# A change to a kernel

A Trainium2 kernel in raw Bass. Each change is traced through the code before it is run; then its result is given, and at the end why.

## The reference

~~~python
import numpy as np
import jax
import jax.numpy as jnp
def _softmax(x, axis=-1):
    return jax.nn.softmax(x, axis=axis)
def _gelu(x):
    return jax.nn.gelu(x, approximate=True)
def _silu(x):
    return jax.nn.silu(x)
def _sigmoid(x):
    return jax.nn.sigmoid(x)
def _layernorm(x, axis=-1, eps=1e-05):
    m = jnp.mean(x, axis=axis, keepdims=True)
    v = jnp.var(x, axis=axis, keepdims=True)
    return (x - m) / jnp.sqrt(v + eps)
def _scatter_add(tgt, idx, src, axis=0):
    return tgt.at[idx].add(src)
def _segment_sum(src, seg, n):
    return jax.ops.segment_sum(src, seg, n)
kernel_name = 'mk_adj_ffn_d1_adj_r2_e6e06a'
def setup_inputs(seed: int=0):
    np.random.seed(seed)
    _w = jnp.asarray
    def _rec_inputs():
        import jax
        import jax.numpy as jnp
        _gk = jax.random.key(seed)
        x = -0.0002928 + 1 * jax.random.normal(jax.random.fold_in(_gk, 1), (128, 64, 128), jnp.float32)
        _a = jax.random.bernoulli(jax.random.fold_in(_gk, 2), 0.125, (128, 64, 64))
        _a = jnp.logical_or(_a, jnp.swapaxes(_a, -1, -2))
        _a = jnp.logical_or(_a, jnp.eye(64, dtype=bool))
        _af = _a.astype(jnp.float32)
        _af = _af * jax.random.uniform(jax.random.fold_in(_gk, 3), (128, 64, 64), jnp.float32, 0.05, 1)
        adj = _af
        return (x, adj)
    x, adj = _rec_inputs()
    def _L0_gnn_setup():
        import jax, jax.numpy as jnp
        import numpy as np
        B, N, D, H = (8, 1024, 128, 512)
        RMS_EPS = 1e-06
        def _rmsnorm(h, w, eps=RMS_EPS):
            var = jnp.mean(jnp.square(h), axis=-1, keepdims=True)
            return h * jax.lax.rsqrt(var + eps) * w
        key = jax.random.key(seed)
        ks = jax.random.split(key, 5)
        x = jax.random.normal(ks[0], (B, N, D), dtype=jnp.float32)
        adjacency = jax.random.uniform(ks[1], (B, N, N), dtype=jnp.float32)
        epsilon = jnp.zeros((), dtype=jnp.float32)
        W1 = jax.random.normal(ks[2], (D, H), dtype=jnp.float32) * (1.0 / np.sqrt(D))
        b1 = jnp.zeros((H,), dtype=jnp.float32)
        rms_weight = jnp.ones((H,), dtype=jnp.float32)
        W2 = jax.random.normal(ks[3], (H, D), dtype=jnp.float32) * (1.0 / np.sqrt(H))
        b2 = jnp.zeros((D,), dtype=jnp.float32)
        return {'x': x, 'adjacency': adjacency, 'epsilon': epsilon, 'W1': W1, 'b1': b1, 'rms_weight': rms_weight, 'W2': W2, 'b2': b2}
    _L0_gnn_all = _L0_gnn_setup()
    _L0_gnn_in = {k: v for k, v in _L0_gnn_all.items() if k in ('epsilon', 'W1', 'b1', 'rms_weight', 'W2', 'b2')}
    del _L0_gnn_all
    def _L0_ffn_setup():
        import jax, jax.numpy as jnp
        import numpy as np
        TOP_K = 2
        key = jax.random.key(seed)
        ks = jax.random.split(key, 4)
        B, L, D, H, E = (8, 2048, 128, 512, 8)
        s = 0.02
        return {'x': jax.random.normal(ks[0], (B, L, D), jnp.float32), 'Wg': jax.random.normal(ks[1], (D, E), jnp.float32) * s, 'bg': jnp.zeros((E,), jnp.float32), 'W1': jax.random.normal(ks[2], (E, D, H), jnp.float32) * s, 'b1': jnp.zeros((E, H), jnp.float32), 'W2': jax.random.normal(ks[3], (E, H, D), jnp.float32) * s, 'b2': jnp.zeros((E, D), jnp.float32)}
    _L0_ffn_all = _L0_ffn_setup()
    _L0_ffn_in = {k: v for k, v in _L0_ffn_all.items() if k in ('Wg', 'bg', 'W1', 'b1', 'W2', 'b2')}
    del _L0_ffn_all
    return {'x': x, 'adj': adj, 'L0_gnn_epsilon': _L0_gnn_in['epsilon'], 'L0_gnn_W1': _L0_gnn_in['W1'], 'L0_gnn_b1': _L0_gnn_in['b1'], 'L0_gnn_rms_weight': _L0_gnn_in['rms_weight'], 'L0_gnn_W2': _L0_gnn_in['W2'], 'L0_gnn_b2': _L0_gnn_in['b2'], 'L0_ffn_Wg': _L0_ffn_in['Wg'], 'L0_ffn_bg': _L0_ffn_in['bg'], 'L0_ffn_W1': _L0_ffn_in['W1'], 'L0_ffn_b1': _L0_ffn_in['b1'], 'L0_ffn_W2': _L0_ffn_in['W2'], 'L0_ffn_b2': _L0_ffn_in['b2']}
def reference(x, adj, L0_gnn_epsilon, L0_gnn_W1, L0_gnn_b1, L0_gnn_rms_weight, L0_gnn_W2, L0_gnn_b2, L0_ffn_Wg, L0_ffn_bg, L0_ffn_W1, L0_ffn_b1, L0_ffn_W2, L0_ffn_b2):
    import jax
    import jax.numpy as jnp
    def _L0_gnn_ref(x, adjacency, epsilon, W1, b1, rms_weight, W2, b2):
        import jax, jax.numpy as jnp
        import numpy as np
        B, N, D, H = (8, 1024, 128, 512)
        RMS_EPS = 1e-06
        def _rmsnorm(h, w, eps=RMS_EPS):
            var = jnp.mean(jnp.square(h), axis=-1, keepdims=True)
            return h * jax.lax.rsqrt(var + eps) * w
        neighbor_sum = jnp.einsum('bnm,bmd->bnd', adjacency, x)
        agg = epsilon * x + neighbor_sum
        h = jnp.einsum('bnd,dh->bnh', agg, W1) + b1
        h = jax.nn.silu(_rmsnorm(h, rms_weight))
        out = jnp.einsum('bnh,hd->bnd', h, W2) + b2
        return out
    def _L0_ffn_ref(x, Wg, bg, W1, b1, W2, b2):
        import jax, jax.numpy as jnp
        import numpy as np
        TOP_K = 2
        B, L, D = x.shape
        E = W1.shape[0]
        xf = x.reshape(-1, D)
        gate_logits = xf @ Wg + bg
        top_w, top_i = jax.lax.top_k(gate_logits, TOP_K)
        top_w = jax.nn.softmax(top_w, axis=-1)
        w_dense = jnp.sum(jax.nn.one_hot(top_i, E, dtype=xf.dtype) * top_w[..., None], axis=1)
        out = jnp.zeros_like(xf)
        for e in range(E):
            h = jax.nn.gelu(xf @ W1[e] + b1[e], approximate=False)
            out = out + w_dense[:, e:e + 1] * (h @ W2[e] + b2[e])
        return out.reshape(B, L, D)
    x = x + _L0_gnn_ref(_layernorm(x, axis=-1), adj, L0_gnn_epsilon, L0_gnn_W1, L0_gnn_b1, L0_gnn_rms_weight, L0_gnn_W2, L0_gnn_b2)
    x = x + _L0_ffn_ref(_layernorm(x, axis=-1), L0_ffn_Wg, L0_ffn_bg, L0_ffn_W1, L0_ffn_b1, L0_ffn_W2, L0_ffn_b2)
    return x
_drawn_inputs = setup_inputs
def setup_inputs(seed=0):
    import zlib
    import numpy as np
    out = dict(_drawn_inputs(seed))
    spreads = {'L0_gnn_b1': (0.0, 0.295),
     'L0_gnn_rms_weight': (1.0, 0.2),
     'L0_gnn_b2': (0.0, 0.1),
     'L0_ffn_bg': (0.0, 0.1),
     'L0_ffn_b1': (0.0, 0.566),
     'L0_ffn_b2': (0.0, 0.1)}
    factors = {}
    for name, (base, spread) in spreads.items():
        noise = np.random.default_rng([zlib.crc32(name.encode()), seed]).standard_normal(out[name].shape)
        drawn = base * np.exp(spread * noise) if base else spread * noise
        out[name] = jnp.asarray(drawn.astype(out[name].dtype))
    for name, factor in factors.items():
        out[name] = (out[name] * factor).astype(out[name].dtype)
    return out
~~~

## The kernel

This version passes the check below. Parts that the changes do not touch are left out, as marked.

~~~python
from contextlib import ExitStack
import numpy as np
import concourse.bass as bass
from concourse import mybir
F32 = mybir.dt.float32
BF16 = mybir.dt.bfloat16
I32 = mybir.dt.int32
U32 = mybir.dt.uint32
ALU = mybir.AluOpType
ACT = mybir.ActivationFunctionType
AX = mybir.AxisListType
P = 128
JT = 4
GROUP = JT * P
SLOTS = 128
TOP_K = 2
RING = 16
BLOCKS = 4
LN_EPS = 1e-5
RMS_EPS = 1e-6
EARLY_GROUPS = 12
STATS_FROM = 5
TOKEN, WEIGHT, MEAN, RSTD, X2 = 0, 1, 3, 4, 5
WID = X2 + P
class Chain:
    def __init__(self, engine, sem):
        self.engine, self.sem, self.n = engine, sem, 0
    def link(self, instruction):
        self.n += 1
        instruction.then_inc(self.sem, 1)
        self.engine.wait_ge(self.sem, self.n)
def moe_gnn(nc, x, x_t, adj_t, epsilon, g_w1, g_b1, vectors, g_w2, g_b2, f_wg, f_bg, f_w1, f_w2, f_b2, out):
    T, D = out.shape
    H = g_w1.shape[1]
    E = f_wg.shape[1]
    NODES = 64
    C = H // P
    G = T // GROUP
    KE = TOP_K * E
    ZW = P + E
    PAY = X2 + ZW
    REGION = T + SLOTS
    DUMMY = E * REGION
    TILES = (T + E * (SLOTS - 1)) // SLOTS
    NT = TOP_K * TILES
    EARLY = (EARLY_GROUPS * GROUP - E * (SLOTS - 1)) // SLOTS
    BLOCK = 2 * C * P + C + P
    OB1, OB2, OW2 = C * P, C * P + C, C * P + C + P
    NV = vectors.shape[0]
    GRW, GB2, FB1 = 0, C, C + 1
    XT_RING, ADJ_RING = 4, 8
    AHEAD = 4
    assert EARLY >= RING + KE and D == P and C == 4 and G > 8 and SLOTS == P
    with ExitStack() as ctx:
        def sb(name, shape, dt=F32):
            return ctx.enter_context(nc.sbuf_tensor(name, shape, dt))
        def sem(name):
            return ctx.enter_context(nc.semaphore(name))
        rows = [nc.dram_tensor(f"dispatched_rows{k}", (DUMMY + SLOTS, WID), F32).ap() for k in range(TOP_K)]
        ident = sb("ident", [P, P])
        eps_ident = sb("eps_ident", [P, P])
        ones = sb("ones", [P, P])
        minus_ones = sb("minus_ones", [P, P])
        ones_bf = sb("ones_bf", [P, P], BF16)
        before = sb("before", [P, P], BF16)
        table_warm = sb("table_warm", [P, 1])
        neg_half = sb("neg_half", [P, 3 * JT])
        expert_no = sb("expert_no", [P, E])
        tile_no = sb("tile_no", [P, 1])
        region_base = sb("region_base", [P, KE])
        pad_rows = sb("pad_rows", [P, WID])
        eps_col = sb("eps_col", [P, 1])
        bg_all = sb("bg_all", [P, E])
# ... lines 74 to 82 left out
        experts = sb("experts", [P, E * BLOCK])
        block_w = sb("block_w", [P, BLOCKS, OW2])
        spare = block_w[:].rearrange("p b w -> p (b w)")
        w1g = spare[:, 0:H]
        b1_row = spare[0:1, H:2 * H]
        w1b_t, w2_t = (spare[:, i * H:(i + 1) * H].rearrange("p (c d) -> p c d", c=C) for i in (3, 4))
        xs = sb("xs", [P, G * JT, P])
        xs_t = sb("xs_t", [P, XT_RING, GROUP])
        adj_in = sb("adj_in", [P, ADJ_RING, JT, NODES])
# ... lines 92 to 106 left out
        payload = sb("payload", [P, G * JT, PAY])
# ... lines 108 to 116 left out
        row_cand = sb("row_cand", [P, JT, KE])
        row_f = sb("row_f", [P, JT * TOP_K])
        row_idx = sb("row_idx", [P, G, JT * TOP_K], I32)
        region_end = sb("region_end", [P, KE], I32)
        count_i = sb("count_i", [P, KE], I32)
        tiles_i = sb("tiles_i", [P, KE], I32)
        tiles_f = sb("tiles_f", [P, KE])
        zeros_e = sb("zeros_e", [P, E])
        tiles_cum = sb("tiles_cum", [P, KE])
        taken_cum = sb("taken_cum", [P, E])
        taken = sb("taken", [P, E])
        taken_step = sb("taken_step", [P, E])
        first_row = sb("first_row", [P, TOP_K])
        skip = sb("skip", [P, KE])
        passed = sb("passed", [P, KE])
        skipped = sb("skipped", [P, KE])
        tile_expert = sb("tile_expert", [P, TOP_K])
        tile_row = sb("tile_row", [P, TOP_K])
        over = sb("over", [P, TOP_K])
        early_expert = sb("early_expert", [P, 1], I32)
        early_row = sb("early_row", [P, 1], I32)
        expert_tab = sb("expert_tab", [P, TOP_K], I32)
        row_tab = sb("row_tab", [P, TOP_K], I32)
        slot_rows = sb("slot_rows", [P, RING, WID])
        slot_n = sb("slot_n", [P, AHEAD + 1, P])
        slot_t = sb("slot_t", [P, 2, SLOTS])
        gelu_t = sb("gelu_t", [P, 2, C, SLOTS])
        y_bias = sb("y_bias", [P, 2, P])
        y_out = sb("y_out", [P, RING, P])
        ps = ctx.enter_context(nc.psum_tensor("ps", [P, 8, 512], F32))
        H_BANKS, X2_BANK, AGG_BANK, QR_BANK, SM_BANK = 3, 3, 5, 6, 7
        MS, PR, TO = 0, 64, 192
        LAST_GATE, LAST_RANKS, LAST_FIRSTS = 9, 9, 11
        SECONDS_FROM = 3
        SECONDS_LEFT = 3 * (G + 1 - SECONDS_FROM)
        TURN_BANK, Y_BANK, FH_BANKS = 5, X2_BANK, 3
        x_loaded = [sem(f"x_loaded{g}") for g in range(G)]
        adj_loaded = [sem(f"adj_loaded{g}") for g in range(G)]
        xt_loaded = [sem(f"xt_loaded{g}") for g in range(G)]
        w1_loaded = sem("w1_loaded")
        b1_loaded = sem("b1_loaded")
        eps_loaded = sem("eps_loaded")
# ... lines 159 to 201 left out
        ends_ready = sem("ends_ready")
        padded = sem("padded")
        early_table_ready = sem("early_table_ready")
        tables_ready = sem("tables_ready")
        slots_loaded = [sem(f"slots_loaded{r}") for r in range(RING)]
        slots_normed = sem("slots_normed")
        slots_turned = sem("slots_turned")
        slots_copied = sem("slots_copied")
        block_ready = sem("block_ready")
        fh_done = sem("fh_done")
        gelu_ready = sem("gelu_ready")
        y_done = sem("y_done")
        y_chain = sem("y_chain")
        y_ready = sem("y_ready")
        added = [sem(f"added{r}") for r in range(RING)]
        def q_bank(g):
            return 1 if g == 1 else QR_BANK
        def live(g):
            return 0 <= g < G
        def after(engine, semaphore, value):
            if value >= 1:
                engine.wait_ge(semaphore, value)
        def cols(g):
            return slice(g * JT, (g + 1) * JT)
        def mean_sq_of(g):
            return powers_in[:, g - 1, 0, :] if g else mean_sq0[:]
        def rrms_of(g, j):
            return powers[:, g - 1, 0, j:j + 1] if g else rrms0[:, j:j + 1]
        def expert_of(engine, i):
            if i < EARLY:
                place = early_expert[i:i + 1, 0:1]
            elif i < TILES:
                place = expert_tab[i - EARLY:i - EARLY + 1, 0:1]
            else:
                place = expert_tab[i - TILES:i - TILES + 1, 1:2]
            return engine.value_load(place, min_val=0, max_val=(E - 1) * BLOCK)
        def row_of(engine, i):
            if i < EARLY:
                place = early_row[i:i + 1, 0:1]
            elif i < TILES:
                place = row_tab[i - EARLY:i - EARLY + 1, 0:1]
            else:
                place = row_tab[i - TILES:i - TILES + 1, 1:2]
            return engine.value_load(place, min_val=0, max_val=DUMMY)
        block = ctx.enter_context(nc.Block())
        @block.sync
        def _(sp):
            def load_x(g):
                sp.dma_start(xs[:, cols(g), :], x[:, cols(g), :]).then_inc(x_loaded[g], 16)
            def load_adj(g):
                sp.dma_start(adj_in[:, g % ADJ_RING, :, :], adj_t[:, cols(g), :]).then_inc(adj_loaded[g], 16)
            def load_xt(g):
                sp.dma_start(xs_t[:, g % XT_RING, :],
                             x_t[:, g * GROUP:(g + 1) * GROUP]).then_inc(xt_loaded[g], 16)
            load_x(0)
            load_adj(0)
            sp.wait_ge(x_loaded[0], 16)
            for g in range(1, G):
                load_x(g)
# ... lines 261 to 264 left out
            for e in range(E):
                blk = experts[:, e * BLOCK:(e + 1) * BLOCK]
                sp.dma_start(blk[:, 0:H], f_w1[e]).then_inc(experts_loaded, 16)
                sp.dma_start(blk[:, OW2:BLOCK].rearrange("p (c d) -> p c d", c=C),
                             f_w2[e].rearrange("(c p) d -> p c d", p=P)).then_inc(experts_loaded, 16)
                sp.dma_start(blk[:, OB2:OB2 + P],
                             f_b2[e:e + 1, :].to_broadcast([P, P])).then_inc(experts_loaded, 16)
            for g in range(XT_RING, G):
                if g + XT_RING < G:
                    sp.wait_ge(adj_ready, g + XT_RING - ADJ_RING + 1)
                    load_adj(g + XT_RING)
                sp.wait_ge(l2_done, g - XT_RING + 1)
                load_xt(g)
            sp.wait_ge(pool_consts, 5)
            for k in range(TOP_K):
                sp.dma_start(rows[k][DUMMY:DUMMY + SLOTS, :], pad_rows[:]).then_inc(padded, 16)
            def pad(g):
                end = sp.value_load(region_end[0:1, g:g + 1], min_val=0, max_val=DUMMY - SLOTS)
                sp.dma_start(rows[g // E][bass.ds(end, SLOTS), :], pad_rows[:]).then_inc(padded, 16)
            def load_slots(i):
                r = i % RING
                if i >= RING:
                    sp.wait_ge(added[r], 16 * (i // RING))
                first = row_of(sp, i)
                sp.dma_start(slot_rows[:, r, :],
                             rows[i // TILES][bass.ds(first, SLOTS), :]).then_inc(slots_loaded[r], 16)
            sp.wait_ge(early_table_ready, 1)
            sp.wait_ge(early_dispatched, 16 * JT * EARLY_GROUPS)
            for i in range(RING):
                if i < 4:
                    sp.wait_ge((h_done, h_done, prefix_done, l2_done)[i],
                               (C * (G - 2) + 1, C * (G - 1), G - 2, G - 1)[i])
                elif i < 6:
                    sp.wait_ge(h_done, (C * (G - 1) + 1, C * G)[i - 4])
                else:
                    sp.wait_ge(slots_normed, i - 5)
                load_slots(i)
            for i in range(RING, EARLY):
                load_slots(i)
                if i == EARLY - 2 * E:
                    sp.wait_ge(ends_ready, 1)
                if i >= EARLY - 2 * E and i % 2 == 0:
                    pad((i - (EARLY - 2 * E)) // 2)
            sp.wait_ge(tables_ready, 1)
            sp.wait_ge(padded, 16 * (E + TOP_K))
            sp.wait_ge(late_dispatched, 16 * JT * (G - EARLY_GROUPS))
            for i in range(EARLY, TILES):
                load_slots(i)
                if i % 3 == 0 and (i - EARLY) // 3 < E:
                    pad(E + (i - EARLY) // 3)
            sp.wait_ge(padded, 16 * (KE + TOP_K))
            sp.wait_ge(second_dispatched, 16 * JT * G)
            for i in range(TILES, NT):
                load_slots(i)
            for r in range(RING):
                sp.wait_ge(added[r], 16 * len(range(r, NT, RING)))
        @block.gpsimd
        def _(pool):
            pool.memset(ident[:], 0.0).then_inc(pool_consts, 1)
            pool.memset(ones[:], 1.0)
            pool.memset(minus_ones[:], -1.0)
            pool.memset(neg_half[:], -0.5)
            pool.wait_ge(pool_consts, 1)
            pool.affine_select(out=ident[:], in_=ident[:], compare_op=ALU.not_equal, fill=1.0,
                               base=0, pattern=[[-1, P]], channel_multiplier=1).then_inc(pool_consts, 1)
            pool.memset(before[:], 0.0).then_inc(pool_consts, 1)
            pool.memset(ones_bf[:], 1.0)
            pool.memset(pad_rows[:], 0.0)
            pool.iota(expert_no[:], [[1, E]], base=0, channel_multiplier=0,
                      allow_small_or_imprecise_dtypes=True)
# ... lines 335 to 337 left out
            def pow_ln1(g):
                pool.wait_ge(var1_ready, g + 1)
                pool.tensor_tensor(rstd1[:, cols(g)], var1[:, cols(g)], neg_half[:, 0:JT],
                                   ALU.pow).then_inc(rstd1_ready, 1)
            def pow_rms0():
                pool.wait_ge(ms_ready, 1)
                pool.tensor_tensor(rrms0[:], mean_sq0[:], neg_half[:, 0:JT], ALU.pow).then_inc(rrms_ready, 1)
            def pow_step(s):
                first = 0 if live(s + 1) else 1
                last = 1 if s == 0 else 3 if live(s + STATS_FROM - 1) else 2
                if first == 0:
                    pool.wait_ge(ms_ready, s + 2)
                if last > 1:
                    pool.wait_ge(var2_ready, s)
                if last > 2:
                    pool.wait_ge(var1_ready, s + STATS_FROM)
                pool.tensor_tensor(powers[:, s, first:last, :], powers_in[:, s, first:last, :],
                                   neg_half[:, 0:(last - first) * JT].rearrange("p (a j) -> p a j", j=JT),
                                   ALU.pow).then_inc(powers_ready, 1)
            def dispatch(g, j, k):
                if k == 1:
                    signal = second_dispatched
                else:
                    signal = early_dispatched if g < EARLY_GROUPS else late_dispatched
                pool.wait_ge(rows_ready, g + 1)
                pool.wait_ge(rstd_stored, g + 1)
                pool.indirect_dma_start(
                    rows[k], bass.IndirectOffsetOnAxis(row_idx[:, g, j * TOP_K + k:j * TOP_K + k + 1], 0),
                    payload[:, g * JT + j, 0:WID], None).then_inc(signal, 16)
            def second(n):
                dispatch(n // JT, n % JT, 1)
            def write_tile(i):
                r = i % RING
                pool.wait_ge(y_ready, i + 1)
                token = bass.IndirectOffsetOnAxis(slot_rows[:, r, TOKEN:TOKEN + 1].bitcast(I32), 0)
                if i < TILES:
                    pool.indirect_dma_start(out, token, y_out[:, r, :], None, bounds_check=T - 1,
                                            oob_is_err=False).then_inc(added[r], 16)
                else:
                    pool.indirect_dma_start(out, token, y_out[:, r, :], None, bounds_check=T - 1,
                                            oob_is_err=False, compute_op=ALU.add).then_inc(added[r], 16)
            def wait_written(i):
                pool.wait_ge(added[i % RING], 16 * (i // RING + 1))
            pow_ln1(0)
            pow_ln1(1)
            pool.iota(tile_no[:], [[1, 1]], base=0, channel_multiplier=1,
                      allow_small_or_imprecise_dtypes=True)
            pool.memset(pad_rows[:, TOKEN:TOKEN + 1].bitcast(I32), T)
            pool.iota(payload[:, :, TOKEN].bitcast(I32), [[P, G * JT]], base=0,
                      channel_multiplier=1).then_inc(pool_consts, 1)
            pow_rms0()
            pow_step(0)
            pow_ln1(2)
            pow_ln1(3)
            pow_ln1(4)
            for s in range(1, G + 1):
                if s < G:
                    pow_step(s)
                if live(s - 2):
                    dispatch(s - 2, 0, 0)
# ... lines 398 to 402 left out
                if live(s - 2):
                    dispatch(s - 2, 2, 0)
                    dispatch(s - 2, 3, 0)
                if s >= SECONDS_FROM:
                    second(3 * (s - SECONDS_FROM) + 1)
                    second(3 * (s - SECONDS_FROM) + 2)
            for i in range(NT):
                if LAST_FIRSTS <= i < LAST_FIRSTS + JT:
                    dispatch(G - 1, i - LAST_FIRSTS, 0)
                n = SECONDS_LEFT + (i - 1) // 5 * 2 + (i % 5 == 3)
                if i % 5 in (1, 3) and n < G * JT:
                    second(n)
                if TILES - 8 <= i < TILES - 1:
                    wait_written(2 * i - TILES)
                    wait_written(2 * i - TILES + 1)
                if i == TILES:
                    wait_written(TILES - 2)
                    wait_written(TILES - 1)
                write_tile(i)
        @block.tensor
        def _(pe):
            def bank(b, first, width):
                return ps[:, b, first:first + width]
            def busy(count):
                for _ in range(count):
                    pe.matmul(bank(QR_BANK, 0, P), ones[:], ones[:], start=True, stop=True)
            def setup_w1_t():
                pe.wait_ge(setup_dve, 1)
                for c in range(C):
                    mm = pe.transpose(bank(1, c * P, P), w1b[:, c * P:(c + 1) * P], ident[:])
                mm.then_inc(setup_pe, 1)
            def setup_quad():
                pe.wait_ge(setup_act, 1)
                for c in range(C):
                    mm = pe.matmul(bank(2, 0, P), w1b_t[:, c, :], w1b_t[:, c, :],
                                   start=(c == 0), stop=(c == C - 1))
                mm.then_inc(setup_pe, 1)
            def setup_turns():
                pe.wait_ge(gate_loaded, 32)
                pe.matmul(bank(4, 0, E), ones[:], wg[:], start=True, stop=True).then_inc(setup_pe, 1)
                pe.transpose(bank(3, 0, NV), vec_rows[:], ident[0:NV, 0:NV]).then_inc(setup_pe, 1)
            def setup_w2_t():
                pe.wait_ge(w2_loaded, 48)
                pe.wait_ge(setup_dve, 4)
                for c in range(C):
                    mm = pe.transpose(bank(3, c * P, P), w2e[:, c, 0:P], ident[:])
                mm.then_inc(setup_pe, 1)
            def setup_gate():
                pe.wait_ge(setup_act, 3)
                pe.wait_ge(setup_dve, 5)
                for c in range(C):
                    pe.matmul(bank(4, c * E, E), w2_t[:, c, :], ident_wg[:, P:ZW], start=True, stop=True)
                pe.matmul(bank(4, C * E, E), b2_rows[:], ident_wg[:, P:ZW],
                          start=True, stop=True).then_inc(setup_pe, 1)
            def aggregate(g):
                pe.wait_ge(xn_ready, g + 1)
                pe.wait_ge(adj_ready, g + 1)
                after(pe, agg_copied, g)
                for j in range(JT):
                    mm = pe.matmul(bank(AGG_BANK, j * P, P), xn[:, g % 3, j, :], adj_blocks[:, g % 4, j, :],
                                   start=True, stop=True)
                mm.then_inc(agg_done, 1)
            def quadratic(g):
                pe.wait_ge(agg_copied, g + 1)
                if g > 1:
                    pe.wait_ge(agg_r_ready, g)
                pe.matmul(bank(q_bank(g), 0, GROUP), quad[:], agg[:, g % 3, :],
                          start=True, stop=True).then_inc(q_done, 1)
            def sum_squares(g):
                pe.wait_ge(prod_ready, g + 1)
                after(pe, ms_ready, g)
                after(pe, prefix_used, g - 2)
                for j in range(JT):
                    mm = pe.matmul(bank(SM_BANK, MS + j, 1), prod[:, j * P:(j + 1) * P], ones[:, 0:1],
                                   start=True, stop=True)
                mm.then_inc(ms_done, 1)
            def spread(g):
                if g == 0:
                    pe.wait_ge(rrms_ready, 1)
                else:
                    pe.wait_ge(powers_ready, g)
                for j in range(JT):
                    mm = pe.transpose(bank(QR_BANK, j * P, P), rrms_of(g, j).to_broadcast([P, P]), ident[:])
                mm.then_inc(spread_done, 1)
            def first_layer(s, chunks):
                pe.wait_ge(agg_r_ready, s + 1)
                for c in chunks:
                    n = C * s + c
                    after(pe, hidden_ready, n - H_BANKS + 1)
                    pe.matmul(bank(n % H_BANKS, 0, GROUP), w1b[:, c * P:(c + 1) * P], agg_r[:, s % 2, :],
                              start=True, stop=True).then_inc(h_done, 1)
            def x2_part(j):
                return bank(X2_BANK + j % 2, j // 2 * ZW, ZW)
            def residual(s, j):
                pe.matmul(x2_part(j), xs_t[:, s % XT_RING, j * P:(j + 1) * P], ident_wg[:],
                          start=True, stop=False)
            def second_layer(s, j):
                for c in range(C):
                    if j == 0:
                        pe.wait_ge(hidden_ready, C * s + c + 1)
                    mm = pe.matmul(x2_part(j), hidden[:, c, j * P:(j + 1) * P], w2e[:, c, :],
                                   start=False, stop=(c == C - 1))
                return mm
            def prefix(g):
# ... lines 507 to 509 left out
                W = JT * KE
# ... lines 511 to 522 left out
            pe.wait_ge(w1_loaded, 16)
            pe.matmul(bank(0, 0, H), minus_ones[:], w1g, start=False, stop=True).then_inc(setup_pe, 1)
            busy(2)
            aggregate(0)
# ... lines 527 to 568 left out
            def turn(i):
                pe.wait_ge(slots_normed, i + 1)
                after(pe, slots_copied, i - 1)
                pe.transpose(bank(TURN_BANK + i % 2, 0, P), slot_n[:, i % (AHEAD + 1), :], ident[:]).then_inc(slots_turned, 1)
# ... lines 573 to 582 left out
            def layer2(i):
# ... lines 584 to 590 left out
                for c in range(C):
                    mm = pe.matmul(bank(Y_BANK + i % 2, 0, P), gelu_t[:, i % 2, c, :],
                                   experts[:, bass.ds(at + (OW2 + c * P), P)],
                                   start=(c == 0), stop=(c == C - 1))
                mm.then_inc(y_done, 1)
            pe.wait_ge(early_table_ready, 1)
            turn(0)
# ... lines 598 to 608 left out
        def _(act):
# ... lines 610 to 622 left out
            def turn_w1():
                act.wait_ge(setup_pe, 2)
                act.copy(spare[:, 3 * H:4 * H], ps[:, 1, :]).then_inc(setup_act, 1)
                act.wait_ge(setup_pe, 3)
                act.activation(quad[:], ps[:, 2, 0:P], ACT.Copy, scale=1.0 / H).then_inc(setup_act, 1)
            def turn_w2():
                act.wait_ge(setup_pe, 6)
                act.copy(spare[:, 4 * H:5 * H], ps[:, 3, :]).then_inc(setup_act, 1)
            def silu(s, c):
                act.wait_ge(h_done, C * s + c + 1)
                if c == 0:
                    after(act, l2_done, s)
                act.activation(hidden[:, c, :], ps[:, (C * s + c) % H_BANKS, :], ACT.Silu,
                               scale=vec_cols[:, GRW + c:GRW + c + 1]).then_inc(hidden_ready, 1)
            def tanh(g):
                act.wait_ge(gap_ready, g + 1)
                act.wait_ge(powers_ready, g + 2)
                act.copy(payload[:, cols(g), RSTD], powers[:, g + 1, 1, :]).then_inc(rstd_stored, 1)
                act.activation(half_tanh[:, cols(g)], gap[:, cols(g)], ACT.Tanh, scale=0.5).then_inc(tanh_ready, 1)
            def copy_agg(g):
                act.wait_ge(agg_done, g + 1)
                after(act, agg_r_ready, g - 2)
                act.activation(agg[:, g % 3, :], ps[:, AGG_BANK, :], ACT.Identity,
                               bias=ones[:, 0:1]).then_inc(agg_copied, 1)
# ... lines 647 to 662 left out
            def copy_slots(i):
                act.wait_ge(slots_turned, i + 1)
                after(act, fh_done, 2 * (i - 1))
                act.copy(slot_t[:, i % 2, :], ps[:, TURN_BANK + i % 2, 0:SLOTS]).then_inc(slots_copied, 1)
            def gelu(i):
                after(act, y_done, i - 1)
                for c in range(C):
                    act.wait_ge(fh_done, 2 * i + c // 2 + 1)
                    act.activation(gelu_t[:, i % 2, c, :],
                                   ps[:, (2 * i + c // 2) % FH_BANKS, c % 2 * SLOTS:(c % 2 + 1) * SLOTS], ACT.Gelu,
                                   bias=block_w[:, i % BLOCKS, OB1 + c:OB1 + c + 1]).then_inc(gelu_ready, 1)
            copy_slots(0)
            for i in range(NT):
# ... lines 676 to 681 left out
        def _(dve):
# ... lines 683 to 687 left out
            def stats1_of(g):
# ... lines 689 to 695 left out
                var = var1[:, cols(g)] if g < STATS_FROM else powers_in[:, g - STATS_FROM + 1, 2, :]
                dve.tensor_scalar(var, mv1[:, cols(g), 1], LN_EPS, None, ALU.add).then_inc(var1_ready, 1)
            def norm1(g):
                if g < STATS_FROM:
# ... lines 700 to 719 left out
            def product(g):
                dve.wait_ge(q_done, g + 1)
                after(dve, ms_done, g)
                dve.tensor_tensor(prod[:], agg[:, g % 3, :], ps[:, q_bank(g), :], ALU.mult).then_inc(prod_ready, 1)
            def mean_square(g):
                dve.wait_ge(ms_done, g + 1)
                dve.tensor_scalar(mean_sq_of(g), ps[:, SM_BANK, MS:MS + JT], RMS_EPS, RMS_EPS,
                                  ALU.add, ALU.max).then_inc(ms_ready, 1)
            def scale_agg(g):
                dve.wait_ge(spread_done, g + 1)
                after(dve, h_done, C * (g - 1))
                dve.tensor_tensor(agg_r[:, g % 2, :], agg[:, g % 3, :], ps[:, QR_BANK, :],
                                  ALU.mult).then_inc(agg_r_ready, 1)
            def take_x2(g):
                dve.wait_ge(l2_done, g + 1)
                for h in range(2):
                    m = dve.tensor_tensor(
                        payload[:, g * JT + h:(g + 1) * JT:2, X2:PAY],
                        ps[:, X2_BANK + h, 0:2 * ZW].rearrange("p (j w) -> p j w", j=2),
                        b2_all[:].rearrange("p (a w) -> p a w", a=1).to_broadcast([P, 2, ZW]), ALU.add)
                    m.then_inc(x2_ready, 1)
            def stats2_of(g):
                dve.wait_ge(x2_ready, 2 * (g + 1))
                for j in range(JT):
                    m = dve.bn_stats(stats2[:, j, :], payload[:, g * JT + j, X2:X2 + P])
                ln2.link(m)
            def moments2_of(g):
                mine = payload[:, cols(g), :]
                for j in range(JT):
                    m = dve.bn_aggr(payload[:, g * JT + j, MEAN:RSTD + 1], stats2[:, j, :])
                ln2.link(m)
                dve.tensor_scalar(powers_in[:, g + 1, 1, :], mine[:, :, RSTD], LN_EPS, None,
                                  ALU.add).then_inc(var2_ready, 1)
            def gate_scores(g):
                dve.wait_ge(powers_ready, g + 2)
# ... lines 755 to 760 left out
            def gate_top(g):
                for j in range(JT):
                    m = dve.max(top_vals[:, j, :], logits[:, j, :])
                gate.link(m)
            def gate_index(g):
                for j in range(JT):
                    m = dve.max_index(top_idx[:, j, :], top_vals[:, j, :], logits[:, j, :])
                gate.link(m)
            def gate_choice(g):
                dve.tensor_tensor(gap[:, cols(g)], top_vals[:, :, 0], top_vals[:, :, 1],
                                  ALU.subtract).then_inc(gap_ready, 1)
                gate.link(dve.tensor_copy(top_no[:], top_idx[:, :, 0:TOP_K]))
                after(dve, prefix_done, g - 1)
                for k in range(TOP_K):
                    m = dve.tensor_tensor(
                        chosen[:, g % 2, :].rearrange("p (j k e) -> p j k e", j=JT, k=TOP_K)[:, :, k, :],
                        top_no[:, :, k:k + 1].to_broadcast([P, JT, E]),
                        expert_no[:].rearrange("p (a e) -> p a e", a=1).to_broadcast([P, JT, E]),
                        ALU.is_equal)
                m.then_inc(chosen_ready, 1)
            def rank_rows(g):
                dve.wait_ge(prefix_done, g + 1)
                ranks.link(dve.tensor_tensor(
                    row_cand[:], ps[:, SM_BANK, PR:PR + JT * KE].rearrange("p (j g) -> p j g", j=JT),
                    next_row[:].rearrange("p (a g) -> p a g", a=1).to_broadcast([P, JT, KE]), ALU.add))
                dve.tensor_tensor(next_row[:], next_row[:], ps[:, SM_BANK, TO:TO + KE],
                                  ALU.add).then_inc(prefix_used, 1)
                ranks.link(dve.tensor_tensor(
                    row_cand[:], row_cand[:], chosen[:, g % 2, :].rearrange("p (j g) -> p j g", j=JT), ALU.mult))
            def place_rows(g):
                ranks.link(dve.tensor_reduce(
                    row_f[:], row_cand[:].rearrange("p j (k e) -> p (j k) e", k=TOP_K), AX.X, ALU.add))
                dve.wait_ge(tanh_ready, g + 1)
                for k in range(TOP_K):
                    dve.tensor_scalar(payload[:, cols(g), WEIGHT + k], half_tanh[:, cols(g)], 0.5 - k, 0.5,
                                      ALU.mult, ALU.add)
                dve.tensor_copy(row_idx[:, g, :], row_f[:]).then_inc(rows_ready, 1)
            def setup_w1():
                dve.wait_ge(setup_pe, 1)
                setup.link(dve.scalar_tensor_tensor(w1b[:], ps[:, 0, :], 1.0 / D, w1g, ALU.mult, ALU.add))
            def setup_wg():
                dve.wait_ge(gate_loaded, 32)
                dve.wait_ge(setup_pe, 4)
                setup.link(dve.scalar_tensor_tensor(ident_wg[:, P:ZW], ps[:, 4, 0:E], -1.0 / D, wg[:],
                                                    ALU.mult, ALU.add))
                setup.link(dve.tensor_copy(ident_wg[:, 0:P], ident[:]))
                dve.wait_ge(setup_pe, 5)
                setup.link(dve.tensor_copy(vec_cols[:], ps[:, 3, 0:NV]))
                setup.link(dve.tensor_copy(b2_rows[:], vec_cols[:, GB2:GB2 + 1].to_broadcast([P, P])))
            def setup_rows():
                for k in range(TOP_K):
                    dve.tensor_scalar(region_base[:, k * E:(k + 1) * E], expert_no[:], float(REGION),
                                      None, ALU.mult)
                    m = dve.tensor_scalar(next_row[:, k * E:(k + 1) * E], expert_no[:], float(REGION),
                                          None, ALU.mult)
                setup.link(m)
            def setup_w2():
                dve.wait_ge(w2_loaded, 48)
                dve.wait_ge(setup_pe, 7)
                setup.link(dve.tensor_copy(w2e[:, :, P:ZW], ps[:, 4, 0:C * E].rearrange("p (c e) -> p c e", c=C)))
                setup.link(dve.tensor_copy(b2_all[:, P:ZW], ps[:, 4, C * E:(C + 1) * E]))
            tables = Chain(dve, table_chain)
            def early_table_1():
# ... lines 824 to 855 left out
            def ends():
                tables.link(dve.tensor_copy(region_end[:], next_row[:]))
                dve.tensor_tensor(tiles_f[:], next_row[:], region_base[:], ALU.subtract).then_inc(ends_ready, 1)
            def last_tables_1():
                dve.wait_ge(ends_ready, 1)
                tables.link(dve.tensor_scalar(count_i[:], tiles_f[:], float(SLOTS - 1), None, ALU.add))
                tables.link(dve.tensor_scalar(tiles_i[:], count_i[:], SLOTS.bit_length() - 1, None,
                                              ALU.logical_shift_right))
                tables.link(dve.tensor_copy(tiles_f[:], tiles_i[:]))
                tables.link(dve.tensor_tensor(tiles_f[:, 0:E], tiles_f[:, 0:E], taken[:], ALU.subtract))
            def last_tables_2():
                dve.tensor_scalar(skip[:], tiles_f[:], -float(SLOTS), float(REGION), ALU.mult, ALU.add)
                for k in range(TOP_K):
                    ks = slice(k * E, (k + 1) * E)
                    m = dve.tensor_tensor_scan(tiles_cum[:, ks], tiles_f[:, ks], zeros_e[:], 0.0, ALU.add, ALU.add)
                tables.link(m)
            def last_tables_3():
                dve.scalar_tensor_tensor(skip[:, 0:E], taken_step[:], float(SLOTS), skip[:, 0:E], ALU.mult, ALU.add)
                tables.link(dve.tensor_scalar(passed[:], tiles_cum[:], tile_no[:, 0:1], None, ALU.is_le))
                dve.tensor_reduce(tile_expert[:], passed[:].rearrange("p (k e) -> p k e", k=TOP_K), AX.X, ALU.add)
            def last_tables_4():
                tables.link(dve.tensor_tensor(skipped[:], passed[:], skip[:], ALU.mult))
                tables.link(dve.tensor_reduce(tile_row[:], skipped[:].rearrange("p (k e) -> p k e", k=TOP_K),
                                              AX.X, ALU.add))
                dve.tensor_scalar(over[:], tile_expert[:], float(E), float(DUMMY), ALU.is_ge, ALU.mult)
            def last_tables_5():
                tables.link(dve.tensor_tensor(tile_row[:], tile_row[:], first_row[:], ALU.add))
                tables.link(dve.tensor_tensor(tile_row[:], tile_row[:], over[:], ALU.add))
                tables.link(dve.tensor_scalar(expert_tab[:], tile_expert[:], float(E - 1), float(BLOCK),
                                              ALU.min, ALU.mult))
                dve.tensor_scalar(row_tab[:], tile_row[:], float(DUMMY), None, ALU.min).then_inc(tables_ready, 1)
            def copy_block(i, at):
                after(dve, y_done, i - BLOCKS + 1)
                dve.tensor_copy(block_w[:, i % BLOCKS, :], experts[:, bass.ds(at, OW2)]).then_inc(block_ready, 1)
            def norm_slots(i):
                dve.wait_ge(slots_loaded[i % RING], 16 * (i // RING + 1))
                after(dve, slots_turned, i - AHEAD)
                row = slot_rows[:, i % RING, :]
                dve.tensor_scalar(slot_n[:, i % (AHEAD + 1), :], row[:, X2:WID], row[:, MEAN:MEAN + 1], row[:, RSTD:RSTD + 1],
                                  ALU.subtract, ALU.mult).then_inc(slots_normed, 1)
            clear = Chain(dve, clear_chain)
            clear.link(dve.memset(adj_blocks[:], 0.0))
# ... lines 898 to 956 left out
                    second_at = expert_of(dve, 1)
                    third_at = expert_of(dve, 2)
                    copy_block(0, first_at)
                if s == G - 1:
                    copy_block(1, second_at)
                    norm_slots(2)
                    norm_slots(3)
                    copy_block(2, third_at)
                if live(s - 1):
                    rank_rows(s - 1)
                    place_rows(s - 1)
            def finish(i):
                r, k = i % RING, i // TILES
                dve.wait_ge(y_done, i + 1)
                dve.tensor_tensor(y_bias[:, i % 2, :], ps[:, Y_BANK + i % 2, 0:P],
                                  block_w[:, i % BLOCKS, OB2:OB2 + P], ALU.add).then_inc(y_chain, 1)
                dve.wait_ge(y_chain, i + 1)
                after(dve, added[r], 16 * (i // RING))
                row = slot_rows[:, r, :]
                weight = row[:, WEIGHT + k:WEIGHT + k + 1]
                if k == 0:
                    m = dve.scalar_tensor_tensor(y_out[:, r, :], y_bias[:, i % 2, :], weight, row[:, X2:WID],
                                                 ALU.mult, ALU.add)
                else:
                    m = dve.tensor_scalar(y_out[:, r, :], y_bias[:, i % 2, :], weight, None, ALU.mult)
                m.then_inc(y_ready, 1)
            take_x2(G - 1)
            at = expert_of(dve, 3)
            for i in range(NT):
                if i + AHEAD < NT:
                    norm_slots(i + AHEAD)
                if i + 3 < NT:
                    copy_block(i + 3, at)
                if i + 4 == EARLY:
                    dve.wait_ge(tables_ready, 1)
                if i + 4 < NT:
                    at = expert_of(dve, i + 4)
                finish(i)
                if i == 0:
                    stats2_of(G - 1)
                if i == 1:
                    moments2_of(G - 1)
                if i == 3:
                    gate_scores(G - 1)
                if i == 4:
                    gate_top(G - 1)
                if i == 5:
                    gate_index(G - 1)
                if i == 6:
                    gate_choice(G - 1)
# ... lines 1007 to 1022 left out
_IN = ["x", "x_t", "adj_t", "epsilon", "g_w1", "g_b1", "vectors", "g_w2", "g_b2", "f_wg", "f_bg", "f_w1", "f_w2",
       "f_b2"]
def kernel(x, adj, L0_gnn_epsilon, L0_gnn_W1, L0_gnn_b1, L0_gnn_rms_weight, L0_gnn_W2, L0_gnn_b2,
# ... lines 1026 to 1028 left out
    B, N, D = x.shape
    E = L0_ffn_Wg.shape[1]
# ... lines 1031 to 1049 left out
    for name in _IN:
        a = np.ascontiguousarray(given[name])
        arrays[f"in_{name}"] = a
        args.append(nc.dram_tensor(f"in_{name}", a.shape, mybir.dt.from_np(a.dtype), kind="ExternalInput").ap())
    out = nc.dram_tensor("out_y", (B * N, D), F32, kind="ExternalOutput").ap()
# ... lines 1055 to 1058 left out
~~~

## The check

Each version is built for the chip and then run in the instruction-level simulator with its race detector on. The run must end, and the outputs must be finite and agree with the reference within bounds. A version can fail by a data race, a semaphore race, a deadlock, NaN or inf, wrong values, a read of memory that it has not written, or a refusal by the build. The simulator fills memory that was never written with NaN and refuses most reads of bytes that still belong to an earlier tile.

## Change 1, to the kernel above

~~~diff
--- before.py
+++ after.py
@@ -20,7 +20,7 @@
 RMS_EPS = 1e-6
 EARLY_GROUPS = 12
 STATS_FROM = 5
-TOKEN, WEIGHT, MEAN, RSTD, X2 = 0, 1, 3, 4, 5
+TOKEN, PLACE, WEIGHT, MEAN, RSTD, X2 = 0, 1, 2, 4, 5, 6
 WID = X2 + P
 class Chain:
     def __init__(self, engine, sem):
@@ -57,6 +57,7 @@
         def sem(name):
             return ctx.enter_context(nc.semaphore(name))
         rows = [nc.dram_tensor(f"dispatched_rows{k}", (DUMMY + SLOTS, WID), F32).ap() for k in range(TOP_K)]
+        first_results = nc.dram_tensor("first_results", (DUMMY + SLOTS, P), F32).ap()
         ident = sb("ident", [P, P])
         eps_ident = sb("eps_ident", [P, P])
         ones = sb("ones", [P, P])
@@ -143,6 +144,7 @@
         gelu_t = sb("gelu_t", [P, 2, C, SLOTS])
         y_bias = sb("y_bias", [P, 2, P])
         y_out = sb("y_out", [P, RING, P])
+        prior = xs[:, 0:RING, :]
         ps = ctx.enter_context(nc.psum_tensor("ps", [P, 8, 512], F32))
         H_BANKS, X2_BANK, AGG_BANK, QR_BANK, SM_BANK = 3, 3, 5, 6, 7
         MS, PR, TO = 0, 64, 192
@@ -214,6 +216,7 @@
         y_chain = sem("y_chain")
         y_ready = sem("y_ready")
         added = [sem(f"added{r}") for r in range(RING)]
+        prior_loaded = [sem(f"prior_loaded{r}") for r in range(RING)]
         def q_bank(g):
             return 1 if g == 1 else QR_BANK
         def live(g):
@@ -288,6 +291,10 @@
                 first = row_of(sp, i)
                 sp.dma_start(slot_rows[:, r, :],
                              rows[i // TILES][bass.ds(first, SLOTS), :]).then_inc(slots_loaded[r], 16)
+                return first
+            def load_prior(i, first):
+                q = (i - TILES) % RING
+                sp.dma_start(prior[:, q, :], first_results[bass.ds(first, SLOTS), :]).then_inc(prior_loaded[q], 16)
             sp.wait_ge(early_table_ready, 1)
             sp.wait_ge(early_dispatched, 16 * JT * EARLY_GROUPS)
             for i in range(RING):
@@ -314,8 +321,11 @@
                     pad(E + (i - EARLY) // 3)
             sp.wait_ge(padded, 16 * (KE + TOP_K))
             sp.wait_ge(second_dispatched, 16 * JT * G)
-            for i in range(TILES, NT):
-                load_slots(i)
+            firsts = [load_slots(i) for i in range(TILES, TILES + RING)]
+            for i in range(TILES, TILES + RING):
+                load_prior(i, firsts[i - TILES])
+            for i in range(TILES + RING, NT):
+                load_prior(i, load_slots(i))
             for r in range(RING):
                 sp.wait_ge(added[r], 16 * len(range(r, NT, RING)))
         @block.gpsimd
@@ -369,20 +379,19 @@
             def write_tile(i):
                 r = i % RING
                 pool.wait_ge(y_ready, i + 1)
-                token = bass.IndirectOffsetOnAxis(slot_rows[:, r, TOKEN:TOKEN + 1].bitcast(I32), 0)
                 if i < TILES:
+                    place = bass.IndirectOffsetOnAxis(slot_rows[:, r, PLACE:PLACE + 1].bitcast(I32), 0)
+                    pool.indirect_dma_start(first_results, place, y_out[:, r, :], None, bounds_check=DUMMY - 1,
+                                            oob_is_err=False).then_inc(added[r], 16)
+                else:
+                    token = bass.IndirectOffsetOnAxis(slot_rows[:, r, TOKEN:TOKEN + 1].bitcast(I32), 0)
                     pool.indirect_dma_start(out, token, y_out[:, r, :], None, bounds_check=T - 1,
                                             oob_is_err=False).then_inc(added[r], 16)
-                else:
-                    pool.indirect_dma_start(out, token, y_out[:, r, :], None, bounds_check=T - 1,
-                                            oob_is_err=False, compute_op=ALU.add).then_inc(added[r], 16)
-            def wait_written(i):
-                pool.wait_ge(added[i % RING], 16 * (i // RING + 1))
             pow_ln1(0)
             pow_ln1(1)
             pool.iota(tile_no[:], [[1, 1]], base=0, channel_multiplier=1,
                       allow_small_or_imprecise_dtypes=True)
-            pool.memset(pad_rows[:, TOKEN:TOKEN + 1].bitcast(I32), T)
+            pool.memset(pad_rows[:, TOKEN:PLACE + 1].bitcast(I32), DUMMY)
             pool.iota(payload[:, :, TOKEN].bitcast(I32), [[P, G * JT]], base=0,
                       channel_multiplier=1).then_inc(pool_consts, 1)
             pow_rms0()
@@ -412,12 +421,6 @@
                 n = SECONDS_LEFT + (i - 1) // 5 * 2 + (i % 5 == 3)
                 if i % 5 in (1, 3) and n < G * JT:
                     second(n)
-                if TILES - 8 <= i < TILES - 1:
-                    wait_written(2 * i - TILES)
-                    wait_written(2 * i - TILES + 1)
-                if i == TILES:
-                    wait_written(TILES - 2)
-                    wait_written(TILES - 1)
                 write_tile(i)
         @block.tensor
         def _(pe):
@@ -794,6 +797,8 @@
                 for k in range(TOP_K):
                     dve.tensor_scalar(payload[:, cols(g), WEIGHT + k], half_tanh[:, cols(g)], 0.5 - k, 0.5,
                                       ALU.mult, ALU.add)
+                dve.tensor_copy(payload[:, cols(g), PLACE].bitcast(I32),
+                                row_f[:].rearrange("p (j k) -> p j k", k=TOP_K)[:, :, 1])
                 dve.tensor_copy(row_idx[:, g, :], row_f[:]).then_inc(rows_ready, 1)
             def setup_w1():
                 dve.wait_ge(setup_pe, 1)
@@ -966,32 +971,52 @@
                     rank_rows(s - 1)
                     place_rows(s - 1)
             def finish(i):
-                r, k = i % RING, i // TILES
+                r = i % RING
                 dve.wait_ge(y_done, i + 1)
                 dve.tensor_tensor(y_bias[:, i % 2, :], ps[:, Y_BANK + i % 2, 0:P],
                                   block_w[:, i % BLOCKS, OB2:OB2 + P], ALU.add).then_inc(y_chain, 1)
                 dve.wait_ge(y_chain, i + 1)
                 after(dve, added[r], 16 * (i // RING))
                 row = slot_rows[:, r, :]
-                weight = row[:, WEIGHT + k:WEIGHT + k + 1]
-                if k == 0:
-                    m = dve.scalar_tensor_tensor(y_out[:, r, :], y_bias[:, i % 2, :], weight, row[:, X2:WID],
-                                                 ALU.mult, ALU.add)
-                else:
-                    m = dve.tensor_scalar(y_out[:, r, :], y_bias[:, i % 2, :], weight, None, ALU.mult)
-                m.then_inc(y_ready, 1)
+                dve.scalar_tensor_tensor(y_out[:, r, :], y_bias[:, i % 2, :], row[:, WEIGHT:WEIGHT + 1],
+                                         row[:, X2:WID], ALU.mult, ALU.add).then_inc(y_ready, 1)
+            def take_second(i):
+                r = i % RING
+                dve.wait_ge(y_done, i + 1)
+                after(dve, added[r], 16 * (i // RING))
+                dve.tensor_tensor(y_out[:, r, :], ps[:, Y_BANK + i % 2, 0:P],
+                                  block_w[:, i % BLOCKS, OB2:OB2 + P], ALU.add).then_inc(y_chain, 1)
+            def close_second(i):
+                r, q = i % RING, (i - TILES) % RING
+                dve.wait_ge(y_chain, i + 1)
+                dve.wait_ge(prior_loaded[q], 16 * ((i - TILES) // RING + 1))
+                dve.scalar_tensor_tensor(y_out[:, r, :], y_out[:, r, :],
+                                         slot_rows[:, r, WEIGHT + 1:WEIGHT + 2], prior[:, q, :],
+                                         ALU.mult, ALU.add).then_inc(y_ready, 1)
             take_x2(G - 1)
             at = expert_of(dve, 3)
             for i in range(NT):
                 if i + AHEAD < NT:
                     norm_slots(i + AHEAD)
+                if TILES < i < TILES + 8:
+                    dve.wait_ge(y_chain, i)
                 if i + 3 < NT:
                     copy_block(i + 3, at)
                 if i + 4 == EARLY:
                     dve.wait_ge(tables_ready, 1)
                 if i + 4 < NT:
                     at = expert_of(dve, i + 4)
-                finish(i)
+                if i < TILES:
+                    finish(i)
+                else:
+                    take_second(i)
+                if i == TILES + 3:
+                    close_second(TILES)
+                if TILES + 4 <= i < TILES + 7:
+                    close_second(2 * i - TILES - 7)
+                    close_second(2 * i - TILES - 6)
+                if i >= TILES + 7:
+                    close_second(i)
                 if i == 0:
                     stats2_of(G - 1)
                 if i == 1:
~~~

### Trace

1. The hunks, in order.
 - The column constants gain `PLACE = 1`; WEIGHT moves to 2 and 3, MEAN to 4, RSTD to 5, X2 to 6.
 - A DRAM tensor `first_results` of (DUMMY + SLOTS, P) appears.
 - `prior = xs[:, 0:RING, :]` aliases the start of `xs`.
 - Sixteen semaphores `prior_loaded` are added.
 - `load_slots` returns its row, and `load_prior` is new.
 - SP's second phase loads sixteen slots, then sixteen priors, then pairs.
 - `write_tile` scatters first tiles to `first_results` by PLACE and second tiles to `out` by TOKEN, without accumulation. `wait_written` and its uses go.
 - `pad_rows` columns 0 and 1 become DUMMY.
 - `place_rows` writes PLACE.
 - `finish` serves first tiles; `take_second` and `close_second` serve second tiles, with a new `y_chain` wait in the loop.

2. The sizes are T = 8192, E = 8, G = 16 and REGION = 8320, so DUMMY = 66560. TILES = (8192 + 1016) // 128 = 71, NT = 142 and EARLY = 40. A row is WID = 134 floats and PAY = 142. Per partition, `payload` grows by 256 bytes, `slot_rows` by 64 and `pad_rows` by 4, which is small. The shifted columns are used by name in the printed lines, and `bn_aggr` still writes the two adjacent columns MEAN and RSTD.

3. Is PLACE written before dispatch? `dve.tensor_copy(payload[:, cols(g), PLACE].bitcast(I32), ...)` reads `row_f` after the reduce that `ranks.link` waited for. Its source [P, 4, 2][:, :, 1] is [P, 4], matching the destination. The next DVE instruction carries `rows_ready`, and `dispatch` waits for it. The DVE queue is strict FIFO. Values below 66560 are exact in fp32. The source index k = 1 is the same one that addresses `rows[1]`, so a first result lands at the second row of the same token.

4. Are all first results in DRAM before any prior is read? SP's `load_slots(71)` has r = 7 and waits `added[7]` at 64, tiles 7, 23, 39, 55. Through i = 79 these waits cover tiles 55 to 63. `load_slots(80)` waits `added[0]` at 80, which covers tile 64; `load_slots(86)` waits `added[6]` at 80, which covers tile 70. All sixteen waits precede the first `load_prior`, so all 71 scatters are ordered before it. The Trainium skill says a DMA that reads another's output must wait for its full completion increment; these waits do so.

5. Does that ordering make a cycle? Tile 70 needs `finish(70)`, preceded by `norm_slots(74)`. Slot 74 has r = 10 and needs only tile 58. On DVE, `close_second(71)` comes at i = 74, after `norm_slots(78)`, whose load needs tile 62. SP can finish 71 to 86 and then load the priors. Later, `load_slots(87)` needs tile 71's write, while `norm_slots(87)` runs at i = 83, long after `close_second(71)`. No cycle shows in the printed lines. The lines of `layer2` that free the Y banks are left out, so their wait cannot be checked.

6. The close order: i = 74 closes 71; i = 75 closes 72 and 73; i = 76 closes 74 and 75; i = 77 closes 76 and 77; i = 78 closes 78; then one each, up to 141. Thus `y_ready` still counts in tile order, which `write_tile` needs. `y_chain` has one increment per tile, all from DVE.

7. Block and slot reuse. At i = 72, `copy_block(75)` overwrites slot 75 % 4 = 3, read by `take_second(71)`. The new `dve.wait_ge(y_chain, 72)` covers that reader. From i = 79, the preceding `close_second(i - 1)` waits `y_chain` at i. For `prior`, tile 87 takes q = 0 again; `added[7]` at 80 follows tile 71's `y_ready`, hence its read of q = 0. The in-place `y_out` read follows the `y_chain` wait. For `xs`, tiles 0 to 15 belong to groups 0 to 3, and SP has passed `tables_ready`, which DVE signals long after reading them; `norm1` is left out in part.

8. Removed waits: `wait_written` ordered plain writes to `out` before accumulates. Only second tiles write `out` now, each token once, so the ordering it gave is no longer needed there.

9. Padding tokens: a pad row's PLACE = DUMMY exceeds `bounds_check=DUMMY - 1`, and its TOKEN = DUMMY exceeds T - 1. Both scatters drop it. The question left is which bytes of `first_results` exist when `load_prior` copies 128 consecutive rows.

10. Who writes `first_results`? Only the indirect scatter in `write_tile`, at rows belonging to real second choices: 8192 rows over eight regions. `pad(g)` and the DUMMY fill go to `rows[k]` only; nothing initializes `first_results`. Example: an expert with 1000 second choices uses eight tiles. Its last tile starts at row 896 of its region, and rows 1000 to 1023 are padding. `rows[1]` holds zeros and DUMMY there, from `pad`. `first_results` there was never written.

11. Dummy tiles do the same. Eight experts need about 64 to 71 second tiles. Those beyond the used count get `over` = DUMMY and clamp to row DUMMY, so `load_prior` reads `first_results[DUMMY:DUMMY + 128]`, rows that the bounds check keeps every scatter away from. Unless all eight counts are multiples of 128, partial tails exist, so the read is practically certain.

12. What happens to those bytes? Never-written memory holds NaN. SP's DMA copies it to `prior[:, q, :]`. `close_second` computes `y_out * weight + prior`; the pad weight is 0, but NaN added stays NaN. The pad partitions of `y_out` are therefore NaN. They stay within their partitions and their scatter is dropped by the bounds check, so `out` itself would be finite. The check, however, also covers NaN on the way and reads of memory that was not written.

13. Registers: `firsts` keeps sixteen row values alive on SP. The Trainium skill does not state a register limit, so this remains open.

14. Weighing: ordering, ring reuse and arithmetic of real tokens hold. The fault met first is the unwritten tail and dummy rows of `first_results`, loaded by SP and turned into NaN in `y_out` by `close_second`. The forecast is a failure by NaN on the way; a refusal of the unwritten read itself is the near alternative, and a pass remains possible if only the final output is tested, since the dropped rows never reach it.

Verdict before the run: it produces NaN or inf (chance of passing: 27 in 100).

### Result

The version produced NaN or inf.

~~~text
NonfiniteError: first_results has 10368 nan elements, 63.28125%
~~~

## Trying a fix

Step 10 found this fault. The message's 10368 elements, 63.28125% of a 128 by 128 window, are 81 whole rows of `first_results`, a partial tail. Zeros are needed past each second-choice end and at DUMMY before `load_prior`; `pad` already has those ends.

~~~diff
--- before.py
+++ after.py
@@ -282,7 +282,10 @@
             for k in range(TOP_K):
                 sp.dma_start(rows[k][DUMMY:DUMMY + SLOTS, :], pad_rows[:]).then_inc(padded, 16)
+            sp.dma_start(first_results[DUMMY:DUMMY + SLOTS, :], pad_rows[:, X2:WID]).then_inc(padded, 16)
             def pad(g):
                 end = sp.value_load(region_end[0:1, g:g + 1], min_val=0, max_val=DUMMY - SLOTS)
                 sp.dma_start(rows[g // E][bass.ds(end, SLOTS), :], pad_rows[:]).then_inc(padded, 16)
+                if g >= E:
+                    sp.dma_start(first_results[bass.ds(end, SLOTS), :], pad_rows[:, X2:WID]).then_inc(padded, 16)
             def load_slots(i):
                 r = i % RING
@@ -314,5 +317,5 @@
                     pad((i - (EARLY - 2 * E)) // 2)
             sp.wait_ge(tables_ready, 1)
-            sp.wait_ge(padded, 16 * (E + TOP_K))
+            sp.wait_ge(padded, 16 * (E + TOP_K + 1))
             sp.wait_ge(late_dispatched, 16 * JT * (G - EARLY_GROUPS))
             for i in range(EARLY, TILES):
@@ -320,5 +323,5 @@
                 if i % 3 == 0 and (i - EARLY) // 3 < E:
                     pad(E + (i - EARLY) // 3)
-            sp.wait_ge(padded, 16 * (KE + TOP_K))
+            sp.wait_ge(padded, 16 * (KE + E + TOP_K + 1))
             sp.wait_ge(second_dispatched, 16 * JT * G)
             firsts = [load_slots(i) for i in range(TILES, TILES + RING)]
~~~

Nine zero fills cover every tail and the dummy rows, and the second `padded` wait, now 16 * 27, precedes all prior loads; the first counts 16 * 11. Fills start at each region's end, so they miss every scattered row. The risks are a race report between fills and scatters, which `rows[1]` already meets in the same form, and a stall over the Y banks: the left-out lines of `layer2` may wait on `y_ready`. Chance of passing: 80 in 100.

The patched version passed the check.

The pass confirms that the fills supply the missing rows and that the check reports no race and no stall; the patched version was not run on a chip. The forecast's stall over `y_ready` was a guess at the left-out lines of `layer2`, and it did not come. The patch cures the unwritten read and keeps the whole change, at the price of nine more writes. Zeroing all of `first_results`, with the first scatter waiting for the zeros to land, should also serve; it was not tried.

## Why change 1 failed

A block copy reads every row it spans, whether or not the result is used later; the check's statement makes memory that was never written NaN. Before the change, block loads touched only `rows[k]`, whose tails `pad` filled and whose rows at DUMMY SP filled separately, and second tiles accumulated into `out` by token.

By the code, a chip would not be harmed: pad rows carry TOKEN = DUMMY, `bounds_check=T - 1` drops them, and the multiply-add keeps each row in its own partition. So the fills change no row of `out` there; what they remove is the read of unwritten rows, which the check forbids.

The trace in hindsight. The forecast was right. Step 10 decided it, with the partial tail as the example; step 11's dummy tile was not the one reported, though the patched version fills its rows too. Steps 12 and 14 place the failure too late: they let SP's load pass and put the NaN in `y_out`, but the message names the source tensor and counts one load, so the read itself was stopped, which step 14 held only as the near alternative. Step 13's doubt about registers is settled for the build, since the version reached the simulator with `firsts` intact. Steps 5 and 7 rested partly on left-out lines (`layer2`, `norm1`); the patched version keeps that schedule and passes.

To carry over. When a change adds a DRAM scratch that is scattered by index but read back in fixed blocks, check who writes the tail rows and dummy rows of each block, even if their results are later dropped.
